# A change to a kernel

A Trainium2 kernel in Tile. Each change is traced through the code before it is run; then its result is given, and at the end why.

## The kernel

This version passes the check below. Parts that the changes do not touch are left out, as marked.

~~~python
from contextlib import ExitStack
import numpy as np
import concourse.bass as bass
import concourse.tile as tile
from concourse import mybir
from concourse._compat import with_exitstack
from concourse.masks import make_identity
F32 = mybir.dt.float32
BF16 = mybir.dt.bfloat16
I32 = mybir.dt.int32
U32 = mybir.dt.uint32
AF = mybir.ActivationFunctionType
ALU = mybir.AluOpType
AX = mybir.AxisListType
PSUM = bass.MemoryType.PSUM
DRAM = bass.MemoryType.DRAM
SP = mybir.EngineType.SP
P = 128
D = 256
KC = D // P
SEG = 512
TT = SEG // P
E = 64
F = 64
TOPK = 4
EPS = 1e-5
H = 16
HD = D // H
HPB = P // HD
GR = 32
NG = P // GR
CH = 128
CAP = 60.0
QS = 256
def bc(ap, axis, n):
    a = ap.unsqueeze(axis)
    shape = list(a.shape)
    shape[axis] = n
    return a.to_broadcast(shape)
def track(steps, lo, hi):
    return [(lo + (hi - lo) * n / len(steps), step) for n, step in enumerate(steps)]
def merge(*tracks):
    for _, step in sorted((s for t in tracks for s in t), key=lambda s: s[0]):
        step()
@with_exitstack
def hybrid_kernel(ctx: ExitStack, tc: tile.TileContext, a: dict, out: bass.AP):
    nc = tc.nc
    B, T, _ = a["x"].shape
    N = B * T
    NSEG = N // SEG
    SPB = T // SEG
    NS = a["swd"].shape[0] // P
    NPAGE = (N * TOPK + E * (P - 1)) // P
    NPAIR = (NPAGE + 1) // 2
    USUAL = [(max(E + 2 + 10 * i, (i + 1) * SEG * TOPK // P + E // 2 + 6) + 1) // 2 for i in range(NSEG)]
    def seg_dram(t, i):
        b, s = divmod(i, SPB)
        return t[b, s * SEG : (s + 1) * SEG, :].rearrange("(t p) d -> p t d", p=P)
    const = ctx.enter_context(tc.tile_pool(name="const", bufs=1))
    dram = ctx.enter_context(tc.tile_pool(name="dram", bufs=1, space=DRAM))
    psum = ctx.enter_context(tc.tile_pool(name="psum", bufs=3, space=PSUM))
    def bank(tag, name, shape=None):
        return psum.tile(shape or [P, SEG], F32, tag=tag, bufs=dict(A=4, B=3, C=1)[tag], name=name)
    ident = const.tile([P, P], F32, name="ident")
    make_identity(nc, ident)
    eps_t = const.tile([P, 1], F32, name="eps_t")
    nc.vector.memset(eps_t, EPS)
    xs = [const.tile([P, TT, D], F32, name=f"x{i}") for i in range(NSEG)]
    nc.sync.dma_start(out=xs[0], in_=seg_dram(a["x"], 0))
    ones = const.tile([P, P], BF16, name="ones")
    nc.vector.memset(ones, 1.0)
    upper = const.tile([P, P], BF16, name="upper")
# ... lines 73 to 76 left out
    experts_i = const.tile([P, E], I32, name="experts_i")
    nc.gpsimd.iota(experts_i, pattern=[[1, E]], base=0, channel_multiplier=0)
    experts = const.tile([P, E], F32, name="experts")
    nc.vector.tensor_copy(out=experts, in_=experts_i)
    none = const.tile([P, E], F32, name="none")
    nc.vector.memset(none, 0.0)
    none_b = const.tile([P, E], BF16, name="none_b")
    nc.vector.memset(none_b, 0.0)
    first_row = const.tile([P, P], BF16, name="first_row")
    nc.gpsimd.memset(first_row, 0.0)
    nc.gpsimd.memset(first_row[0:1, :], 1.0)
    pages_i = const.tile([P, 2], I32, name="pages_i")
    nc.gpsimd.iota(pages_i, pattern=[[1, 2]], base=0, channel_multiplier=2)
    pages = const.tile([P, 2], F32, name="pages")
    nc.vector.tensor_copy(out=pages, in_=pages_i)
    usual = const.tile([P, NSEG], F32, name="usual")
    for i in range(NSEG):
        nc.gpsimd.memset(usual[:, i : i + 1], 2.0 * USUAL[i])
    wr_sb = const.tile([P, KC, E], F32, name="wr_sb")
    rbias = const.tile([P, E], F32, name="rbias")
    WD = KC * 2 * F
    wx = dram.tile([E, P, WD + P], F32, name="wx")
    sent = dram.tile([NPAIR * P, 2, D], F32, name="sent")
    made = dram.tile([NPAIR * P, 2, D], F32, name="made")
    rows_sent = sent.rearrange("r j d -> (r j) d")
    rows_made = made.rearrange("r j d -> (r j) d")
    def pairs_until(i):
        return min(NPAIR, (((i + 1) * SEG * TOPK + E * (P - 1)) // P + 1) // 2)
    PACE, LAG = 2, 7.0
    big = ctx.enter_context(tc.tile_pool(name="big", bufs=1))
    def wide(n, name):
        return big.tile([P, 4 * D], F32, tag=f"wide{n}", name=name)
    def load_router():
        nc.sync.dma_start(out=wr_sb, in_=a["router_w"].rearrange("(k p) f -> p k f", p=P))
        nc.sync.dma_start(out=rbias, in_=a["router_bias"].partition_broadcast(P))
    def load_shared(what, place=wide):
        got = []
        for n, w in enumerate(("swg", "swu", "swd")):
            t = place(n, f"{what}{w}").rearrange("p (k f) -> p k f", f=a[w].shape[1])
            nc.sync.dma_start(out=t, in_=a[w].rearrange("(k p) f -> p k f", p=P))
            got.append(t)
        return got
    def clear_pages(zeros, lo, hi):
        nc.sync.dma_start(
            out=sent[lo * P : hi * P].rearrange("(c p) j d -> p c (j d)", p=P),
            in_=bc(zeros, 1, hi - lo),
        )
# ... lines 124 to 136 left out
    W, Z = 2 * CH, CH - 1
    tab = dram.tile([P, H, W], F32, name="tab")
    def layernorm(pool, tiles, i, rows=None):
        n = len(tiles)
        mv = pool.tile([P, n, 2], F32, tag="ln_mv", name=f"mv_{i}")
        for t, xt in enumerate(tiles):
            st = pool.tile([P, 6], F32, tag="ln_st", name=f"st_{i}_{t}")
            nc.vector.bn_stats(out=st, in_=xt)
            nc.vector.bn_aggr(out=mv[:, t, :], in_=st)
        rstd = pool.tile([P, n], F32, tag="ln_rstd", name=f"rstd_{i}")
        nc.scalar.activation(out=rstd, in_=mv[:, :, 1], func=AF.Sqrt, bias=eps_t)
        nc.vector.reciprocal(out=rstd, in_=rstd)
        off = pool.tile([P, n], F32, tag="ln_off", name=f"off_{i}")
# ... lines 150 to 152 left out
        where, bufs = rows or (pool, 2)
        xn = where.tile([P, n, D], F32, tag="ln_xn", bufs=bufs, name=f"xn_{i}")
# ... lines 155 to 159 left out
        return xn
    def transposed(xn, n, xnT, i):
        for k in range(KC):
            tp = bank("B", f"tp_{i}_{k}", [P, n * P])
            for t in range(n):
                nc.tensor.transpose(
                    tp[:, t * P : (t + 1) * P], xn[:, t, k * P : (k + 1) * P], ident
                )
            nc.any.tensor_copy(out=xnT[:, k, :], in_=tp)
    class Ffn:
        def __init__(self, name, pool, keep, deep):
            self.name, self.pool, self.keep = name, pool, keep
            self.deep = deep
            self.xnT, self.pick, self.turned, self.weights = {}, {}, None, None
            self.rows = (pool, 2)
            self.end, self.room = none, None
            self.upto = self.keep.tile([P, NSEG, E], F32, tag="upto", bufs=1, name=f"upto_{name}")
        def route(self, i):
            pool, nm = self.pool, f"{self.name}{i}"
            st = {}
            def norm():
                st["xn"] = layernorm(pool, [xs[i][:, t, :] for t in range(TT)], nm, self.rows)
                self.xnT[i] = self.turned(i)
                transposed(st["xn"], TT, self.xnT[i], nm)
            def logits():
                xnT = self.xnT[i]
                lp = bank("B", f"lp_{nm}", [P, TT, E])
                for t in range(TT):
                    for k in range(KC):
                        nc.tensor.matmul(
                            lp[:, t, :], lhsT=xnT[:, k, t * P : (t + 1) * P], rhs=wr_sb[:, k, :],
                            start=(k == 0), stop=(k == KC - 1),
                        )
                lg = pool.tile([P, TT, E], F32, tag="lg", name=f"lg_{nm}")
                nc.scalar.copy(out=lg, in_=lp)
                st["lg"] = lg
            def pick():
                lg = st["lg"]
                sel = pool.tile([P, TT, E], F32, tag="sel", bufs=1, name=f"sel_{nm}")
                nc.vector.tensor_add(out=sel, in0=lg, in1=bc(rbias, 1, TT))
                m8 = pool.tile([P, TT, 8], F32, tag="m8", name=f"m8_{nm}")
                ix = pool.tile([P, TT, 8], U32, tag="ix", name=f"ix_{nm}")
# ... lines 202 to 204 left out
                ixf = pool.tile([P, TT, TOPK], F32, tag="ixf", name=f"ixf_{nm}")
                nc.vector.tensor_copy(out=ixf, in_=ix[:, :, :TOPK])
                oh = pool.tile([P, TT, TOPK, E], BF16, tag="oh", bufs=1, name=f"oh_{nm}")
                nc.vector.tensor_tensor(
                    out=oh.rearrange("p t k e -> p (t k) e"), in0=bc(experts, 1, TT * TOPK),
                    in1=bc(ixf.rearrange("p t k -> p (t k)"), 2, E), op=ALU.is_equal,
                )
                st["oh"] = oh
            def rank():
                oh = st["oh"]
                rk = bank("B", f"rk_{nm}", [P, TT + 1, E])
                terms = []
                for k in range(TOPK):
                    for t in range(TT):
                        terms.append((rk[:, t, :], upper, oh[:, t, k, :]))
                        n = TT - t
                        terms.append((rk[:, t + 1 :, :], ones, bc(oh[:, t, k, :], 1, n)))
                room = bc(self.room if i else none_b, 1, TT + 1)
                nc.tensor.matmul(rk, lhsT=first_row, rhs=room, start=True, stop=False)
                for n, (o, l, r) in enumerate(terms):
                    nc.tensor.matmul(o, lhsT=l, rhs=r, start=False, stop=n + 1 == len(terms))
                st["rk"] = rk
            def place():
                rk, end = st["rk"], self.end
                total = rk[:, TT, :]
                def small(n, dt=F32):
                    return pool.tile([P, E], dt, tag=f"bk_{n}", bufs=1, name=f"{n}_{nm}")
                count = small("count", I32)
                nc.vector.tensor_scalar_add(out=count, in0=total, scalar1=float(P - 1))
                nc.vector.tensor_scalar(
                    out=count, in0=count, scalar1=P.bit_length() - 1, scalar2=None,
                    op0=ALU.logical_shift_right,
                )
# ... lines 238 to 240 left out
                nc.vector.tensor_tensor_scan(
                    out=upto, data0=none, data1=new,
                    initial=self.upto[:, i - 1, E - 1 : E] if i else 0.0, op0=ALU.add, op1=ALU.add,
                )
                nc.vector.tensor_sub(out=jump, in0=upto, in1=new)
                nc.vector.scalar_tensor_tensor(
                    out=jump, in0=jump, scalar=float(P), in1=end, op0=ALU.mult, op1=ALU.subtract
                )
                pos, far = (
                    pool.tile([P, TT, E], F32, tag=n, bufs=b, name=f"{n}_{nm}")
                    for n, b in (("pos", 2), ("far", 1))
                )
                nc.vector.scalar_tensor_tensor(
                    out=far, in0=rk[:, :TT, :], scalar=0.0, in1=bc(jump, 1, TT),
                    op0=ALU.is_ge, op1=ALU.mult,
                )
                nc.vector.tensor_add(out=far, in0=far, in1=bc(end, 1, TT))
                nc.vector.tensor_add(out=pos, in0=rk[:, :TT, :], in1=far)
                if i + 1 < NSEG:
                    nc.vector.scalar_tensor_tensor(
# ... lines 261 to 265 left out
                    self.end = pool.tile([P, E], F32, tag="bk_end", name=f"end_{nm}")
                    nc.vector.tensor_add(out=self.end, in0=end, in1=more)
                    self.room = pool.tile([P, E], BF16, tag="bk_room", name=f"room_{nm}")
# ... lines 269 to 274 left out
            def of_picked(oh, v, what):
                tmp = pool.tile([P, TT, TOPK, E], F32, tag="tmp", bufs=1, name=f"{what}t_{nm}")
                nc.vector.tensor_mul(out=tmp, in0=oh, in1=bc(v, 2, TOPK))
                got = self.keep.tile([P, TT * TOPK], F32, tag=what, name=f"{what}_{nm}")
                nc.vector.tensor_reduce(
                    out=got, in_=tmp.rearrange("p t k e -> p (t k) e"), axis=AX.X, op=ALU.add
                )
                return got
            def weigh():
                row = of_picked(st["oh"], st["pos"], "row")
                to, sl, pg = (
                    self.keep.tile([P, TT * TOPK], U32, tag=n, bufs=b, name=f"{n}_{nm}")
# ... lines 287 to 306 left out
                mx = pool.tile([P, TT], F32, tag="mx", name=f"mx_{nm}")
# ... lines 308 to 310 left out
                sm = pool.tile([P, TT], F32, tag="sm", name=f"sm_{nm}")
# ... lines 312 to 314 left out
                self.pick[i] = dict(to=to, w=w)
            def send(t):
                for k in range(TOPK):
                    c = t * TOPK + k
# ... lines 319 to 329 left out
        def shared(self, i):
            nm = f"{self.name}{i}"
            st = {}
            def up(c):
                if c == 0:
                    st["h"] = self.pool.tile([P, NS, SEG], F32, tag="sh", bufs=1, name=f"sh_{nm}")
                s = slice(c * P, (c + 1) * P)
                g, u = bank("A", f"g_{nm}_{c}"), bank("A", f"u_{nm}_{c}")
                for ps, w in ((g, self.weights[0]), (u, self.weights[1])):
                    for k in range(KC):
                        nc.tensor.matmul(
                            ps, lhsT=w[:, k, s], rhs=self.xnT[i][:, k, :],
                            start=(k == 0), stop=(k == KC - 1),
                        )
                h = st["h"][:, c, :]
                nc.scalar.activation(out=h, in_=g, func=AF.Silu)
                nc.vector.tensor_mul(out=h, in0=u, in1=h)
            def down(q):
                o = bank("C", f"o_{nm}_{q}", [P, 2, D])
                for t in range(2):
                    s = slice((2 * q + t) * P, (2 * q + t + 1) * P)
                    for c in range(NS):
                        nc.tensor.matmul(
                            o[:, t, :], lhsT=st["h"][:, c, s], rhs=self.weights[2][:, c, :],
                            start=(c == 0), stop=(c == NS - 1),
                        )
                xt = xs[i][:, 2 * q : 2 * q + 2, :]
                nc.vector.tensor_add(out=xt, in0=o, in1=xt)
            return [lambda c=c: up(c) for c in range(NS)] + [
                lambda q=q: down(q) for q in range(TT // 2)
            ]
        def plan(self):
            before = self.pool.tile([P, 2, NSEG * E], F32, tag="tmp", bufs=1, name=f"before_{self.name}")
            nc.vector.tensor_tensor(
                out=before, in0=bc(self.upto.rearrange("p s e -> p (s e)"), 1, 2),
                in1=bc(pages, 2, NSEG * E), op=ALU.is_le,
            )
            taking = self.pool.tile([P, 2], F32, tag="taking", bufs=1, name=f"taking_{self.name}")
            nc.vector.tensor_reduce(out=taking, in_=before, axis=AX.X, op=ALU.add)
            over = self.pool.tile([P, NSEG], F32, tag="over", bufs=1, name=f"over_{self.name}")
            nc.vector.tensor_tensor(out=over, in0=self.upto[:, :, E - 1], in1=usual, op=ALU.is_gt)
            some = self.pool.tile([P, 1], F32, tag="some", bufs=1, name=f"some_{self.name}")
            nc.vector.tensor_reduce(out=some, in_=over, axis=AX.X, op=ALU.add)
            self.over = self.pool.tile([P, 1], I32, tag="n_over", bufs=1, name=f"n_over_{self.name}")
            nc.vector.tensor_copy(out=self.over, in_=some)
            self.owner = self.pool.tile([P, 2], I32, tag="plan", bufs=1, name=f"owner_{self.name}")
            nc.vector.tensor_copy(out=self.owner, in_=taking)
            nc.vector.tensor_scalar(
                out=self.owner, in0=self.owner, scalar1=E - 1, scalar2=None, op0=ALU.bitwise_and
            )
        def in_order(self, arm):
            n = nc.values_load(
                self.over[0:1, 0:1], min_val=0, max_val=NSEG,
                skip_runtime_bounds_check_because="plan() counts segments",
            )
            with tc.If(n < 1) as as_usual:
                arm(lambda i: USUAL[i])
            with as_usual.Else():
                arm(pairs_until)
        def routed(self, pool, until):
            st, first, last = {}, until(0), until(NSEG - 1)
            def load(p):
                nm = f"{self.name}{p}"
                _, got = nc.values_load_multi_w_load_instructions(
                    self.owner[p : p + 1, :], engines=[SP], min_val=0, max_val=E - 1,
                    skip_runtime_bounds_check_because="place() counts at most E - 1 experts",
                )
                x = pool.tile([P, 2, D], F32, tag="rx", bufs=self.deep[0], name=f"rx_{nm}")
                w = pool.tile([P, 2, WD + P], F32, tag="rw", bufs=self.deep[0], name=f"rw_{nm}")
                nc.sync.dma_start(out=x, in_=sent[p * P : (p + 1) * P])
                for j, e in enumerate(got):
                    nc.sync.dma_start(
                        out=w[:, j], in_=wx[bass.ds(e, 1)].rearrange("e p c -> p (e c)")
                    )
                st[p] = dict(x=x, w=w)
            def up(p):
                nm, s = f"{self.name}{p}", st[p]
                tp = bank("B", f"rt_{nm}", [P, KC, 2, P])
                for j in range(2):
                    for k in range(KC):
                        nc.tensor.transpose(
                            tp[:, k, j, :], s["x"][:, j, k * P : (k + 1) * P], ident
                        )
                xT = pool.tile([P, KC, 2, P], F32, tag="rxT", bufs=2, name=f"rxT_{nm}")
                nc.vector.tensor_copy(out=xT, in_=tp)
                s["xT"] = xT
            def mid(p):
# ... lines 417 to 424 left out
                act = pool.tile([P, 2, P], F32, tag="rs", bufs=2, name=f"rs_{nm}")
                nc.scalar.activation(out=act[F:], in_=gu[:F], func=AF.Silu)
                h = pool.tile([P, 2, P], F32, tag="rh", bufs=2, name=f"rh_{nm}")
# ... lines 428 to 430 left out
            def down(p):
                nm, s = f"{self.name}{p}", st.pop(p)
                y = pool.tile([P, 2, D], F32, tag="ry", bufs=self.deep[1], name=f"ry_{nm}")
# ... lines 434 to 443 left out
                nc.scalar.dma_start(out=made[p * P : (p + 1) * P], in_=y)
            def step(p):
                if p < last:
                    load(p)
                for d, f in ((2, up), (3, mid), (4, down)):
                    if 0 <= p - d < last:
                        f(p - d)
            return track([lambda p=p: step(p) for p in range(last + 4)], 0, last + 4)
        def gather(self, i, pool, until):
            nm, s = f"{self.name}{i}", self.pick[i]
            ready = [min(until(NSEG - 1), until(i) + PACE * t) for t in range(TT)]
            got = {}
            def fetch(t):
                y = pool.tile([P, TOPK, D], F32, tag="gy", bufs=self.deep[2], name=f"gy_{nm}_{t}")
                for k in range(TOPK):
                    c = t * TOPK + k
                    nc.gpsimd.indirect_dma_start(
                        out=y[:, k, :], out_offset=None,
                        in_=rows_made[: ready[t] * 2 * P, :],
                        in_offset=bass.IndirectOffsetOnAxis(ap=s["to"][:, c : c + 1], axis=0),
                    )
                got[t] = y
            def add(t):
                for k in range(TOPK):
                    c = t * TOPK + k
                    tc.keep_in_program_order(nc.vector.scalar_tensor_tensor(
                        out=xs[i][:, t, :], in0=got[t][:, k, :], scalar=s["w"][:, c : c + 1],
                        in1=xs[i][:, t, :], op0=ALU.mult, op1=ALU.add,
                    ))
            return [lambda t=t: fetch(t) for t in range(TT)], [lambda t=t: add(t) for t in range(TT)]
        def gathers(self, pool, until):
            out = []
            for i in range(NSEG):
                at = until(i) + 3.5
                fetch, add = self.gather(i, pool, until)
                out += [track(fetch, at, at + PACE * TT), track(add, at + LAG, at + LAG + PACE * TT)]
            return out
    def stage_1(ctx: ExitStack, ffn, pf):
        pa = ctx.enter_context(tc.tile_pool(name="pa", bufs=1))
        rvk = pa.tile([P, KC, 3 * D], F32, name="rvk")
        wout = pa.tile([P, KC, D], F32, name="wout")
        w_t = pa.tile([P, KC], F32, name="w_t")
        u_t = pa.tile([P, KC], F32, name="u_t")
        nc.sync.dma_start(out=rvk, in_=a["W_rvk"].rearrange("(k p) d -> p k d", p=P))
        nc.sync.dma_start(out=w_t, in_=a["time_decay"])
        nc.sync.dma_start(out=u_t, in_=a["time_first"])
        nc.sync.dma_start(out=wout, in_=a["W_out"].rearrange("(k p) d -> p k d", p=P))
        load_router()
        ffn.weights = load_shared("f1_")
        nc.sync.dma_start(out=xs[1], in_=seg_dram(a["x"], 1))
        zeros = pa.tile([P, 2 * D], F32, name="zeros")
        nc.vector.memset(zeros, 0.0)
        done = 0
        for i in range(NSEG):
            if i > 1:
                nc.sync.dma_start(out=xs[i], in_=seg_dram(a["x"], i))
            clear_pages(zeros, done, pairs_until(i))
            done = pairs_until(i)
        w_neg = pa.tile([P, KC], F32, name="w_neg")
        nc.scalar.activation(out=w_neg, in_=w_t, func=AF.Exp)
        nc.vector.tensor_scalar_mul(out=w_t, in0=w_neg, scalar1=-1.0)
        u_cap, cap = pa.tile([P, KC], F32, name="u_cap"), pa.tile([P, 1], F32, name="cap")
        nc.vector.tensor_scalar(
            out=u_cap, in0=u_t, scalar1=-1.0, scalar2=CAP, op0=ALU.mult, op1=ALU.add
        )
        nc.vector.memset(cap, CAP)
        carry = {}
        def wkv(i):
            st = {}
            def norm():
                xn = layernorm(pf, [xs[i][:, t, :] for t in range(TT)], f"a{i}")
                st["xnT"] = pa.tile([P, KC, SEG], F32, tag="xnTa", bufs=2, name=f"xnT_a{i}")
                transposed(xn, TT, st["xnT"], f"a{i}")
            def project(hf, what):
                ps = bank("A", f"rvk_{i}_{hf}_{what}")
                lo = what * D + hf * P
                for k in range(KC):
                    nc.tensor.matmul(
                        ps, lhsT=rvk[:, k, lo : lo + P], rhs=st["xnT"][:, k, :],
                        start=(k == 0), stop=(k == KC - 1),
                    )
                return ps
            def work(tag, hf, width=SEG, bufs=2):
                return pa.tile([P, width], F32, tag=tag, bufs=bufs, name=f"{tag}_{i}_{hf}")
            def inputs(hf):
                r, v, k = work("r", hf, bufs=3), work("v", hf, bufs=3), work("k", hf)
                nc.scalar.copy(out=k, in_=project(hf, 2))
                nc.scalar.copy(out=v, in_=project(hf, 1))
                nc.scalar.activation(out=r, in_=project(hf, 0), func=AF.Sigmoid)
                st[hf] = dict(r=r, v=v, k=k)
            def start(t, hf, n, first):
                if i % SPB == 0:
                    nc.vector.memset(t[:, 0:1], first)
                else:
                    nc.vector.tensor_copy(out=t[:, 0:1], in_=carry[hf][n][:, SEG:])
                carry.setdefault(hf, {})[n] = t
            def weights(hf):
                s = st[hf]
                k = s["k"]
                o = work("o", hf, SEG + 1, bufs=3)
                start(o, hf, "o", -1e38)
                nc.vector.tensor_tensor_scan(
                    out=o[:, 1:], data0=w_t[:, hf : hf + 1].to_broadcast([P, SEG]), data1=k,
                    initial=o[:, 0:1], op0=ALU.add, op1=ALU.max,
                )
                nc.vector.tensor_sub(out=k, in0=k, in1=o[:, :SEG])
                a2, b2, c = (work(n, hf) for n in ("a2", "b2", "c"))
                nc.scalar.activation(out=a2, in_=k, func=AF.Relu, bias=w_neg[:, hf : hf + 1])
                nc.scalar.activation(
                    out=b2, in_=k, func=AF.Relu, scale=-1.0, bias=w_t[:, hf : hf + 1]
                )
                nc.scalar.activation(
                    out=c, in_=k, func=AF.Relu, scale=-1.0, bias=u_cap[:, hf : hf + 1]
                )
                nc.scalar.activation(out=a2, in_=a2, func=AF.Exp, scale=-1.0)
                nc.scalar.activation(out=b2, in_=b2, func=AF.Exp, scale=-1.0)
                nc.scalar.activation(out=c, in_=c, func=AF.Exp, scale=-1.0, bias=cap)
                s.update(a2=a2, b2=b2, c=c)
            def sums(hf):
                s = st[hf]
                v, a2, b2, c = (s[n] for n in ("v", "a2", "b2", "c"))
                p, q = (work(n, hf, SEG + 1, bufs=3) for n in "pq")
                start(q, hf, "q", 0.0)
                start(p, hf, "p", 0.0)
                nc.vector.tensor_tensor_scan(
                    out=q[:, 1:], data0=a2, data1=b2, initial=q[:, 0:1], op0=ALU.mult, op1=ALU.add
                )
                nc.vector.tensor_mul(out=b2, in0=b2, in1=v)
                nc.vector.tensor_tensor_scan(
                    out=p[:, 1:], data0=a2, data1=b2, initial=p[:, 0:1], op0=ALU.mult, op1=ALU.add
                )
                y = pa.tile([P, SEG], F32, tag=f"y{hf}", bufs=2, name=f"y_{i}_{hf}")
                num, den = a2, b2
                nc.vector.tensor_add(out=den, in0=c, in1=q[:, :SEG])
                nc.vector.reciprocal(out=den, in_=den)
                nc.vector.tensor_mul(out=num, in0=c, in1=v)
                nc.vector.tensor_add(out=num, in0=num, in1=p[:, :SEG])
                nc.vector.tensor_mul(out=num, in0=num, in1=s["r"])
                nc.vector.tensor_mul(out=y, in0=num, in1=den)
                st[f"y{hf}"] = y
            def output(h):
                op = bank("B", f"op_{i}_{h}", [P, 2, D])
                for t in range(2):
                    c0 = (2 * h + t) * P
                    for hf in range(KC):
                        nc.tensor.matmul(
                            op[:, t, :], lhsT=st[f"y{hf}"][:, c0 : c0 + P], rhs=wout[:, hf, :],
                            start=(hf == 0), stop=(hf == KC - 1),
                        )
                xt = xs[i][:, 2 * h : 2 * h + 2, :]
                nc.vector.tensor_add(out=xt, in0=op, in1=xt)
            return norm, inputs, weights, sums, output
        g16 = const.tile([H, 1], F32, name="g16")
        nc.sync.dma_start(out=g16, in_=a["gamma"])
        pw16 = pf.tile([H, W], F32, tag="lg", name="pw16")
        nc.vector.memset(pw16[:, :Z], 0.0)
# ... lines 600 to 602 left out
        while n < CH:
# ... lines 604 to 607 left out
            n *= 2
        nc.sync.dma_start(out=tab.rearrange("m h w -> h m w"), in_=bc(pw16, 1, P))
        lay_out_experts()
        tracks = []
        for i in range(NSEG):
            norm, inputs, weights, sums, output = wkv(i)
            at = 2 * i
            tracks.append([(at - 2.9, norm)])
            for hf in range(KC):
                tracks.append([
                    (at + hf - 2 + 0.1 * n, lambda f=f, hf=hf: f(hf))
                    for n, f in ((0, inputs), (10, weights), (20, sums))
                ])
# ... lines 621 to 628 left out
    def stage_2(ctx: ExitStack):
        pb = ctx.enter_context(tc.tile_pool(name="pb", bufs=1))
        pw = ctx.enter_context(tc.tile_pool(name="pw", bufs=2))
        NQ = T // QS
        CPQ = QS // CH
# ... lines 634 to 637 left out
        cols = {n: pb.tile([P, KC], F32, name=f"b_{n}") for n in ("bq", "bk", "bg", "gn_w", "gn_b")}
        for n, t in cols.items():
            nc.sync.dma_start(out=t, in_=a[n])
        bv_bc = pb.tile([P, D], F32, name="bv_bc")
        bo_3 = pb.tile([3, D], F32, name="bo_3")
        nc.sync.dma_start(out=bv_bc, in_=a["bv"].partition_broadcast(P))
        nc.sync.dma_start(out=bo_3, in_=a["bo"].partition_broadcast(3))
        bo_rows = pb.tile([3, D], BF16, name="bo_rows")
        part = pw.tile([3, D], BF16, tag="bo_part", bufs=1, name="bo_part")
        sums = pw.tile([3, D], F32, tag="bo_sums", bufs=1, name="bo_sums")
# ... lines 648 to 657 left out
        decay = pb.tile([P, H, CH], F32, name="decay")
# ... lines 659 to 662 left out
        qdec = pb.tile([P, KC, CH], F32, name="qdec")
# ... lines 664 to 671 left out
        hmask = pb.tile([P, HPB], F32, name="hmask")
# ... lines 673 to 681 left out
        odd = pb.tile([P, 2], F32, name="odd")
# ... lines 683 to 685 left out
        bq2 = pb.tile([P, KC, 2], F32, name="bq2")
        nc.vector.tensor_mul(out=bq2, in0=bc(cols["bq"], 2, 2), in1=bc(odd, 1, KC))
        stay = pb.tile([P, KC, P], F32, name="stay")
# ... lines 689 to 692 left out
        v_wide = [pb.tile([P, H // 2, 2, GR], F32, name=f"v_wide{n}") for n in range(2)]
        for t in v_wide:
            nc.gpsimd.memset(t, 0.0)
        def v_of(t):
            return bass.AP(
                tensor=t.tensor, offset=t.offset,
                ap=[list(t.ap[0]), [2 * GR, H // 2], [GR + HD, 2], [1, HD]],
            )
        hmean = pb.tile([P, HPB, HD], F32, name="hmean")
        nc.vector.tensor_scalar_mul(out=hmean, in0=bc(hmask, 2, HD), scalar1=1.0 / HD)
        def xtile(b, t):
            i, t = divmod(b * (T // P) + t, TT)
            return xs[i][:, t, :]
        def normed(b, s, what):
            xnT = pw.tile([P, KC, QS], F32, tag="xnTb", bufs=1, name=f"xnT_{what}{b}_{s}")
            tiles = [xtile(b, s * CPQ + t) for t in range(CPQ)]
            xn = layernorm(pw, tiles, f"{what}{b}_{s}")
            transposed(xn, CPQ, xnT, f"{what}{b}_{s}")
            return xnT
        def into(dst, func, bias):
            def take(m, ps):
                nc.scalar.activation(out=dst[:, m, :], in_=ps, func=func, bias=bias[:, m : m + 1])
            return take
        def project_T(take, w, xnT, name):
            for m in range(KC):
                ps = bank("B", f"{name}_{m}", [P, QS])
                for k in range(KC):
                    nc.tensor.matmul(
                        ps, lhsT=w[:, k, m * P : (m + 1) * P], rhs=xnT[:, k, :],
                        start=(k == 0), stop=(k == KC - 1),
                    )
                take(m, ps)
        def batch(b):
            retT = pb.tile([P, KC, T], F32, tag="retT", name=f"retT_{b}")
            gT = pb.tile([P, KC, T], F32, tag="gT", name=f"gT_{b}")
            seg, ch, S = {}, {}, {}
            def enter(j):
                s, jj = divmod(j, CPQ)
                nm = f"{b}_{j}"
                if jj == 0:
                    xnT = normed(b, s, "b")
                    kT = pw.tile([P, KC, QS], F32, tag="kT", bufs=1, name=f"kT_{nm}")
                    qx = pw.tile([P, KC, CPQ, 2, CH], F32, tag="qx", bufs=1, name=f"qx_{nm}")
                    qs = pw.tile([P, KC, CPQ, CH], F32, tag="qs", name=f"qs_{nm}")
                    def take_q(m, ps):
                        ps = ps.rearrange("p (c n) -> p c n", n=CH)
                        for b2 in range(2):
                            nc.scalar.activation(
                                out=qx[:, m, :, b2, :], in_=ps, func=AF.Identity,
                                scale=odd[:, b2 : b2 + 1], bias=bq2[:, m, b2 : b2 + 1],
                            )
                        nc.vector.scalar_tensor_tensor(
                            out=qs[:, m], in0=ps, scalar=cols["bq"][:, m : m + 1],
                            in1=bc(qdec[:, m, :], 1, CPQ), op0=ALU.add, op1=ALU.mult,
                        )
# ... lines 748 to 771 left out
                kd = pw.tile([P, H, HD], F32, tag="kd", name=f"kd_{nm}")
# ... lines 773 to 777 left out
                new = pw.tile([P, KC, P], F32, tag="S", name=f"S_{nm}")
# ... lines 779 to 795 left out
            def scores(j):
                sc = [bank("A", f"sc_{b}_{j}_{g}", [P, KC, 2, CH]) for g in range(NG)]
                for k in range(KC):
                    for g in range(NG):
                        r = slice(g * GR, (g + 1) * GR)
                        nc.tensor.matmul(
                            sc[g][:, k], lhsT=ch[j]["kT"][r, k, :], rhs=ch[j]["qx"][r, k],
                            start=True, stop=True,
                        )
                ch[j]["sc"] = sc
            def decayed(j, g):
                pm = pw.tile([P, KC, 2, CH], F32, tag="pm", bufs=5, name=f"pm_{b}_{j}_{g}")
                nc.vector.tensor_mul(
                    out=pm, in0=ch[j]["sc"][g],
                    in1=decay.rearrange("p (k g b) n -> p g k b n", k=KC, b=2)[:, g],
                )
                ch[j]["pm"][g] = pm
# ... lines 813 to 830 left out
            def part(j, g):
                if g == 0 and j < T // CH:
                    enter(j)
                    scores(j)
                if g == 1 and j > 0:
                    values(j - 1)
                if j < T // CH:
                    decayed(j, g)
            def stats():
                FM = 512
                mv = pw.tile([P, KC, 2], F32, tag="gmv", name=f"gmv_{b}")
                for k in range(KC):
                    st = pw.tile([P, T // FM, 6], F32, tag="gst", name=f"gst_{b}_{k}")
# ... lines 844 to 847 left out
                mean = pw.tile([P, KC], F32, tag="gmean", name=f"gmean_{b}")
                dev = pw.tile([P, KC], F32, tag="gdev", name=f"gdev_{b}")
                scale = pw.tile([P, KC], F32, tag="gscale", name=f"gscale_{b}")
# ... lines 851 to 857 left out
                nc.tensor.matmul(vp, lhsT=hm, rhs=dev, start=True, stop=True)
                nc.scalar.activation(out=scale, in_=vp, func=AF.Sqrt, bias=eps_t)
                nc.vector.reciprocal(out=scale, in_=scale)
                nc.vector.tensor_mul(out=scale, in0=scale, in1=cols["gn_w"])
                nc.vector.tensor_mul(out=mean, in0=mean, in1=scale)
                nc.vector.tensor_sub(out=mean, in0=cols["gn_b"], in1=mean)
                state.update(shift=mean, scale=scale)
            def output(s):
                shift, scale = state["shift"], state["scale"]
                c = slice(s * QS, (s + 1) * QS)
                for k in range(KC):
                    nc.scalar.activation(
                        out=retT[:, k, c], in_=retT[:, k, c], func=AF.Identity,
                        scale=scale[:, k : k + 1], bias=shift[:, k : k + 1],
                    )
                nc.vector.tensor_mul(out=gT[:, :, c], in0=retT[:, :, c], in1=gT[:, :, c])
                for t in range(s * CPQ, (s + 1) * CPQ):
                    op = bank("C", f"op_{b}_{t}", [P, D])
                    nc.tensor.matmul(op, lhsT=ones[:3, :], rhs=bo_rows, start=True, stop=False)
                    for k in range(KC):
                        nc.tensor.matmul(
                            op, lhsT=gT[:, k, t * P : (t + 1) * P], rhs=wo[:, k, :],
                            start=False, stop=(k == KC - 1),
                        )
                    xt = xtile(b, t)
                    nc.vector.tensor_add(out=xt, in0=op, in1=xt)
            return (
                [lambda j=j, g=g: part(j, g) for j in range(T // CH + 1) for g in range(NG)]
                + [stats]
                + [lambda s=s: output(s) for s in range(NQ)]
            )
        return batch
    keep = ctx.enter_context(tc.tile_pool(name="keep", bufs=NSEG))
    pf = ctx.enter_context(tc.tile_pool(name="pf", bufs=2))
    f1 = Ffn("f1_", pf, keep, (4, 2, 4))
    f2 = Ffn("f2_", pf, keep, (6, 4, 6))
    def right(name):
        return tc.tile_pool(name=name, bufs=2, side="right", reuse_waits="tile")
    BESIDE, FILL = 2, 3
    EARLY = B // 2
    BATCH = 24
    with ExitStack() as held:
        with right("turned1") as pt, ExitStack() as inner:
            f1.turned = lambda i: pt.tile([P, KC, SEG], F32, tag="xnT", bufs=3, name=f"xnT_f1_{i}")
            with ExitStack() as own:
                stage_1(own, f1, pf)
            pr = inner.enter_context(right("pr1"))
            pg = inner.enter_context(right("pg"))
            batch = stage_2(held)
            def first_layer(until):
                at = until(0) + 14
                merge(
                    f1.routed(pr, until), *f1.gathers(pg, until),
                    *(track(batch(b), at + b * BATCH, at + (b + 1) * BATCH) for b in range(EARLY)),
                )
            f1.in_order(first_layer)
        with right("turned") as pt:
            f2.turned = lambda i: pt.tile([P, KC, SEG], F32, tag="xnT", bufs=7, name=f"xnT_f2_{i}")
            f2.rows = (pt, 3)
            f2.weights = load_shared(
                "f2_", lambda n, name: pt.tile([P, 4 * D], F32, tag=f"w{n}", bufs=1, name=name)
            )
            beside = []
            for b in range(EARLY, B):
                at = (b - EARLY) * BATCH
                beside.append(track(batch(b), at, at + BATCH))
            for i in range(NSEG - SPB):
                n = i - EARLY * SPB
                at, step = (BATCH + n * BATCH / SPB, BATCH / SPB) if n >= 0 else (
                    i * BATCH / (EARLY * SPB), BATCH / (EARLY * SPB)
                )
                choose, send = f2.route(i)
                beside.append(track(choose + send, at, at + step))
                if i < BESIDE:
                    beside.append(track(f2.shared(i), at + step, at + 2 * step))
            merge(*beside)
            held.close()
            last = []
            for n, i in enumerate(range(NSEG - SPB, NSEG)):
                choose, send = f2.route(i)
                last += [
                    track(choose[:2], 0, 0.2), track(choose[2:], n + 0.2, n + 1),
                    track(send, SPB, SPB + 1),
                ]
            fill = []
            for i in range(BESIDE, BESIDE + FILL):
                fill += f2.shared(i)
            merge(*last, track(fill, 1, SPB))
            f2.plan()
            pr = held.enter_context(tc.tile_pool(name="pr2", bufs=2, reuse_waits="tile"))
            def second_layer(until):
                side, stores = [], []
                for i in range(BESIDE + FILL, NSEG - 1):
                    side += f2.shared(i)
                gathers = f2.gathers(pr, until)
                for i in range(NSEG):
                    store = lambda i=i: nc.sync.dma_start(out=seg_dram(out, i), in_=xs[i])
                    stores.append((gathers[2 * i + 1][-1][0] + 0.1, store))
                n = until(NSEG - 1)
                merge(
                    f2.routed(pr, until), *gathers, stores, track(side, 0.5, n - 4),
                    track(f2.shared(NSEG - 1), n - 3, n + 4 + LAG),
                )
            f2.in_order(second_layer)
def _columns(v):
    return np.ascontiguousarray(v.reshape(-1, P).T)
def _layout(i):
    A, Bn, F = "L0_attn_a_", "L0_attn_b_", "L0_ffn_"
    def flat(w):
        return np.ascontiguousarray(w.transpose(1, 0, 2).reshape(w.shape[1], -1))
    return {
        "x": i[A + "x"],
        "W_rvk": np.ascontiguousarray(i[A + "W_rvk"].T),
        "W_out": np.ascontiguousarray(i[A + "W_out"].T),
        "time_decay": _columns(i[A + "time_decay"]),
        "time_first": _columns(i[A + "time_first"]),
        "wq": i[Bn + "wq"],
        "wk": i[Bn + "wk"],
        "wv": i[Bn + "wv"],
        "wg_b": i[Bn + "wg"],
        "wo": i[Bn + "wo"],
        "bq": _columns(i[Bn + "bq"]),
        "bk": _columns(i[Bn + "bk"]),
        "bg": _columns(i[Bn + "bg"]),
        "gn_w": _columns(i[Bn + "gn_w"]),
        "gn_b": _columns(i[Bn + "gn_b"]),
        "bv": i[Bn + "bv"],
        "bo": i[Bn + "bo"],
        "gamma": i[Bn + "gamma"].reshape(-1, 1),
        "router_w": i[F + "router_w"],
        "router_bias": i[F + "router_bias"],
        "wg": flat(i[F + "wg"]),
        "wu": flat(i[F + "wu"]),
        "wd": i[F + "wd"].reshape(-1, D),
        "swg": flat(i[F + "swg"]),
        "swu": flat(i[F + "swu"]),
        "swd": i[F + "swd"].reshape(-1, D),
    }
def kernel(**inputs):
    import concourse.bacc as bacc
    from concourse.bass_utils import run_bass_kernel_spmd
    nc = bacc.Bacc("TRN2", target_bir_lowering=False, num_devices=1)
    arrays, args = {}, {}
    for name, v in _layout({k: np.asarray(v) for k, v in inputs.items()}).items():
        v = np.ascontiguousarray(v)
        arrays[f"in_{name}_dram"] = v
        args[name] = nc.dram_tensor(
# ... lines 1005 to 1007 left out
    out = nc.dram_tensor("out_0_dram", shape, F32, kind="ExternalOutput").ap()
# ... lines 1009 to 1013 left out
~~~

## The check

Each version is built for the chip and then run in the instruction-level simulator with its race detector on. The run must end, and the outputs must be finite and agree with the reference within bounds. A version can fail by a data race, a semaphore race, a deadlock, NaN or inf, wrong values, a read of memory that it has not written, or a refusal by the build. The simulator fills memory that was never written with NaN and refuses most reads of bytes that still belong to an earlier tile. Tile gives a tile its slot at its first write; tiles of one tag take their slots in the order in which the code first writes them, while other ready work may be reordered; a deadlock over slots is found when the kernel is built. The race detector takes semaphore waits and drains, with what follows from them, as order. Queue order serves between TensorE's matmuls and transposes, except in the row-tile case below; on another engine it does not order a compute instruction's write after an earlier compute instruction's read, whatever the distance. It also counts as data races, when nothing orders them, two engines on one PSUM bank and 32-partition quadrant, reads included; two matmuls from different row tiles of one tiling mode into one bank and quadrant; and two Pool instructions in which different Q7 cores both read or both write the same 16 partitions, the cores being counted from each operand's start partition. A wait on an engine's compute instruction covers its earlier compute instructions. Most reads of SBUF or PSUM bytes last written under another tensor's name are refused, padding included.

## Change 1, to the kernel above

~~~diff
--- before.py
+++ after.py
@@ -30,7 +30,7 @@
 GR = 32
 NG = P // GR
 CH = 128
-CAP = 60.0
+CAP = 40.0
 QS = 256
 def bc(ap, axis, n):
     a = ap.unsqueeze(axis)
@@ -211,14 +211,18 @@
                 )
                 st["oh"] = oh
             def rank():
-                oh = st["oh"]
                 rk = bank("B", f"rk_{nm}", [P, TT + 1, E])
-                terms = []
-                for k in range(TOPK):
-                    for t in range(TT):
-                        terms.append((rk[:, t, :], upper, oh[:, t, k, :]))
-                        n = TT - t
-                        terms.append((rk[:, t + 1 :, :], ones, bc(oh[:, t, k, :], 1, n)))
+                sums = pool.tile([P, TT, TOPK - 1, E], BF16, tag="tmp", bufs=1, name=f"sums_{nm}")
+                picked, lo, n = st["oh"], 0, TOPK // 2
+                while n:
+                    both = sums[:, :, lo : lo + n]
+                    with nc.allow_low_precision("0 or 1"):
+                        nc.vector.tensor_add(out=both, in0=picked[:, :, :n], in1=picked[:, :, n:])
+                    picked, lo, n = both, lo + n, n // 2
+                picked = picked[:, :, 0]
+                terms = [(rk[:, :TT, :], upper, picked)]
+                for t in range(TT):
+                    terms.append((rk[:, t + 1 :, :], ones, bc(picked[:, t, :], 1, TT - t)))
                 room = bc(self.room if i else none_b, 1, TT + 1)
                 nc.tensor.matmul(rk, lhsT=first_row, rhs=room, start=True, stop=False)
                 for n, (o, l, r) in enumerate(terms):
@@ -377,7 +381,9 @@
             nc.vector.tensor_scalar(
                 out=self.owner, in0=self.owner, scalar1=E - 1, scalar2=None, op0=ALU.bitwise_and
             )
-        def in_order(self, arm):
+        def in_order(self, arm, until=None):
+            if until:
+                return arm(until)
             n = nc.values_load(
                 self.over[0:1, 0:1], min_val=0, max_val=NSEG,
                 skip_runtime_bounds_check_because="plan() counts segments",
@@ -488,15 +494,14 @@
         nc.sync.dma_start(out=w_t, in_=a["time_decay"])
         nc.sync.dma_start(out=u_t, in_=a["time_first"])
         nc.sync.dma_start(out=wout, in_=a["W_out"].rearrange("(k p) d -> p k d", p=P))
+        for i in range(1, NSEG):
+            nc.sync.dma_start(out=xs[i], in_=seg_dram(a["x"], i))
         load_router()
         ffn.weights = load_shared("f1_")
-        nc.sync.dma_start(out=xs[1], in_=seg_dram(a["x"], 1))
         zeros = pa.tile([P, 2 * D], F32, name="zeros")
         nc.vector.memset(zeros, 0.0)
         done = 0
         for i in range(NSEG):
-            if i > 1:
-                nc.sync.dma_start(out=xs[i], in_=seg_dram(a["x"], i))
             clear_pages(zeros, done, pairs_until(i))
             done = pairs_until(i)
         w_neg = pa.tile([P, KC], F32, name="w_neg")
@@ -529,7 +534,7 @@
                 r, v, k = work("r", hf, bufs=3), work("v", hf, bufs=3), work("k", hf)
                 nc.scalar.copy(out=k, in_=project(hf, 2))
                 nc.scalar.copy(out=v, in_=project(hf, 1))
-                nc.scalar.activation(out=r, in_=project(hf, 0), func=AF.Sigmoid)
+                nc.scalar.activation(out=r, in_=project(hf, 0), func=AF.Tanh, scale=0.5)
                 st[hf] = dict(r=r, v=v, k=k)
             def start(t, hf, n, first):
                 if i % SPB == 0:
@@ -568,18 +573,28 @@
                 nc.vector.tensor_tensor_scan(
                     out=q[:, 1:], data0=a2, data1=b2, initial=q[:, 0:1], op0=ALU.mult, op1=ALU.add
                 )
+                den, inv = work("den", hf), work("inv", hf)
+                nc.vector.tensor_add(out=den, in0=c, in1=q[:, :SEG])
+                nc.scalar.activation(out=inv, in_=den, func=AF.Ln)
+                nc.scalar.activation(out=inv, in_=inv, func=AF.Exp, scale=-1.0)
                 nc.vector.tensor_mul(out=b2, in0=b2, in1=v)
                 nc.vector.tensor_tensor_scan(
                     out=p[:, 1:], data0=a2, data1=b2, initial=p[:, 0:1], op0=ALU.mult, op1=ALU.add
                 )
                 y = pa.tile([P, SEG], F32, tag=f"y{hf}", bufs=2, name=f"y_{i}_{hf}")
-                num, den = a2, b2
-                nc.vector.tensor_add(out=den, in0=c, in1=q[:, :SEG])
-                nc.vector.reciprocal(out=den, in_=den)
+                num = a2
                 nc.vector.tensor_mul(out=num, in0=c, in1=v)
                 nc.vector.tensor_add(out=num, in0=num, in1=p[:, :SEG])
-                nc.vector.tensor_mul(out=num, in0=num, in1=s["r"])
-                nc.vector.tensor_mul(out=y, in0=num, in1=den)
+                nc.vector.scalar_tensor_tensor(
+                    out=num, in0=s["r"], scalar=1.0, in1=num, op0=ALU.add, op1=ALU.mult
+                )
+                nc.vector.tensor_mul(out=den, in0=den, in1=inv)
+                nc.vector.scalar_tensor_tensor(
+                    out=inv, in0=den, scalar=2.0, in1=inv, op0=ALU.subtract, op1=ALU.mult
+                )
+                nc.vector.scalar_tensor_tensor(
+                    out=y, in0=num, scalar=-0.5, in1=inv, op0=ALU.mult, op1=ALU.mult
+                )
                 st[f"y{hf}"] = y
             def output(h):
                 op = bank("B", f"op_{i}_{h}", [P, 2, D])
@@ -890,75 +905,81 @@
     keep = ctx.enter_context(tc.tile_pool(name="keep", bufs=NSEG))
     pf = ctx.enter_context(tc.tile_pool(name="pf", bufs=2))
     f1 = Ffn("f1_", pf, keep, (4, 2, 4))
-    f2 = Ffn("f2_", pf, keep, (6, 4, 6))
     def right(name):
         return tc.tile_pool(name=name, bufs=2, side="right", reuse_waits="tile")
     BESIDE, FILL = 2, 3
-    EARLY = B // 2
     BATCH = 24
-    with ExitStack() as held:
-        with right("turned1") as pt, ExitStack() as inner:
-            f1.turned = lambda i: pt.tile([P, KC, SEG], F32, tag="xnT", bufs=3, name=f"xnT_f1_{i}")
-            with ExitStack() as own:
-                stage_1(own, f1, pf)
-            pr = inner.enter_context(right("pr1"))
-            pg = inner.enter_context(right("pg"))
+    EARLY = 3
+    turned1 = ctx.enter_context(right("turned1"))
+    def turned(pool, name, i, bufs):
+        return pool.tile([P, KC, SEG], F32, tag="xnT", bufs=bufs, name=f"xnT_{name}_{i}")
+    f1.turned = lambda i: turned(turned1, "f1", i, EARLY)
+    with ExitStack() as own:
+        stage_1(own, f1, pf)
+    def first_layer(until):
+        f2 = Ffn("f2_", pf, keep, (6, 4, 6))
+        held = ExitStack()
+        first = until(0) + 14
+        cut = until(NSEG - 1) + 4 + LAG + PACE * TT
+        with right("pr1") as pr, right("pg") as pg:
             batch = stage_2(held)
-            def first_layer(until):
-                at = until(0) + 14
-                merge(
-                    f1.routed(pr, until), *f1.gathers(pg, until),
-                    *(track(batch(b), at + b * BATCH, at + (b + 1) * BATCH) for b in range(EARLY)),
-                )
-            f1.in_order(first_layer)
+            batches = []
+            for b in range(B):
+                batches += track(batch(b), first + b * BATCH, first + (b + 1) * BATCH)
+            merge(
+                f1.routed(pr, until), *f1.gathers(pg, until), [s for s in batches if s[0] < cut]
+            )
         with right("turned") as pt:
-            f2.turned = lambda i: pt.tile([P, KC, SEG], F32, tag="xnT", bufs=7, name=f"xnT_f2_{i}")
+            f2.turned = lambda i: (
+                turned(turned1, "f2", i, EARLY) if i < EARLY else turned(pt, "f2", i, NSEG - EARLY)
+            )
             f2.rows = (pt, 3)
             f2.weights = load_shared(
                 "f2_", lambda n, name: pt.tile([P, 4 * D], F32, tag=f"w{n}", bufs=1, name=name)
             )
-            beside = []
-            for b in range(EARLY, B):
-                at = (b - EARLY) * BATCH
-                beside.append(track(batch(b), at, at + BATCH))
-            for i in range(NSEG - SPB):
-                n = i - EARLY * SPB
-                at, step = (BATCH + n * BATCH / SPB, BATCH / SPB) if n >= 0 else (
-                    i * BATCH / (EARLY * SPB), BATCH / (EARLY * SPB)
-                )
+            last = NSEG - SPB
+            done = first + (B - 1) * BATCH
+            lead = last - SPB
+            at = [cut + (done - cut) * n / lead for n in range(lead)]
+            at += [done + BATCH * n / SPB for n in range(SPB + 1)]
+            beside = [[s for s in batches if s[0] >= cut]]
+            for i in range(last):
                 choose, send = f2.route(i)
-                beside.append(track(choose + send, at, at + step))
+                beside.append(track(choose + send, at[i], at[i + 1]))
                 if i < BESIDE:
-                    beside.append(track(f2.shared(i), at + step, at + 2 * step))
+                    beside.append(track(f2.shared(i), at[i + 1], at[i + 3]))
             merge(*beside)
             held.close()
-            last = []
-            for n, i in enumerate(range(NSEG - SPB, NSEG)):
+            ending = []
+            for n, i in enumerate(range(last, NSEG)):
                 choose, send = f2.route(i)
-                last += [
+                ending += [
                     track(choose[:2], 0, 0.2), track(choose[2:], n + 0.2, n + 1),
                     track(send, SPB, SPB + 1),
                 ]
             fill = []
             for i in range(BESIDE, BESIDE + FILL):
                 fill += f2.shared(i)
-            merge(*last, track(fill, 1, SPB))
+            merge(*ending, track(fill, 1, SPB))
             f2.plan()
-            pr = held.enter_context(tc.tile_pool(name="pr2", bufs=2, reuse_waits="tile"))
-            def second_layer(until):
-                side, stores = [], []
-                for i in range(BESIDE + FILL, NSEG - 1):
-                    side += f2.shared(i)
-                gathers = f2.gathers(pr, until)
-                for i in range(NSEG):
-                    store = lambda i=i: nc.sync.dma_start(out=seg_dram(out, i), in_=xs[i])
-                    stores.append((gathers[2 * i + 1][-1][0] + 0.1, store))
-                n = until(NSEG - 1)
-                merge(
-                    f2.routed(pr, until), *gathers, stores, track(side, 0.5, n - 4),
-                    track(f2.shared(NSEG - 1), n - 3, n + 4 + LAG),
-                )
-            f2.in_order(second_layer)
+            with tc.tile_pool(name="pr2", bufs=2, reuse_waits="tile") as pr:
+                f2.in_order(
+                    lambda u: second_layer(f2, pr, u), pairs_until if until is pairs_until else None
+                )
+    def second_layer(f2, pr, until):
+        side, stores = [], []
+        for i in range(BESIDE + FILL, NSEG - 1):
+            side += f2.shared(i)
+        gathers = f2.gathers(pr, until)
+        for i in range(NSEG):
+            store = lambda i=i: nc.sync.dma_start(out=seg_dram(out, i), in_=xs[i])
+            stores.append((gathers[2 * i + 1][-1][0] + 0.1, store))
+        n = until(NSEG - 1)
+        merge(
+            f2.routed(pr, until), *gathers, stores, track(side, 0.5, n - 4),
+            track(f2.shared(NSEG - 1), n - 3, n + 4 + LAG),
+        )
+    first_layer(pairs_until)
 def _columns(v):
     return np.ascontiguousarray(v.reshape(-1, P).T)
 def _layout(i):
~~~

### Trace

1. Hunks in diff order.
   - `CAP` 60 → 40: feeds `u_cap` and the `cap` tile.
   - `rank`: sums the four one-hots in a new BF16 tile `sums` (`pf`, tag `tmp`, bufs 1); 5 terms replace 32 on PSUM `rk`.
   - `in_order`: optional `until` skips the `tc.If`.
   - `stage_1`: `xs[1..]` loads move ahead of the router and shared-weight loads.
   - `inputs`: Tanh with scale 0.5 replaces Sigmoid.
   - `sums(hf)`: new tags `den` and `inv` in `pa`; reciprocal becomes Ln, Exp and one Newton step.
   - Pools and schedule: `turned1` outlives stage 1 and serves `f2` for i < 3; `pt` holds the other `xnT`; all batches form one list split at `cut`; both layers run with `pairs_until`, without an If.

2. Sizes. `NPAIR` must fit 128 partitions of `owner`, and `range(2, 5)` plus `track(fill, 1, SPB)` fit B=4, T=1024: SPB=2, NSEG=8, N=4096. Then NPAGE=(16384+8064)//128=191 and NPAIR=96. The shape is inferred, because the input lines are not printed.

3. `rank` trips. n=2: `both = sums[:, :, 0:2]` from `oh[:, :, :2]` and `oh[:, :, 2:]`, each [P,4,2,64]. n=1: `both = sums[:, :, 2:3]` from slots 0 and 1. Then n=0. Every byte read is written first and input and output are disjoint. `picked[:, :, 0]` is [P,4,64]. Top-4 indices are distinct, so values are 0 or 1, exact in BF16.
   Term one covers `rk[:, :4]` (256 columns); t=0 adds to `rk[:, 1:5]` with 4 copies, t=3 to `rk[:, 4:5]` with 1. The `start=True` matmul covers all 5×64 columns first, so later terms accumulate. The totals match the 32 old terms.

4. Can tag `tmp` with one buffer lock up? `sums` takes 4·3·64·2=1536 B, under the 4096 B of the `of_picked` tile. Its last reader is `rank`'s matmuls; `weigh` writes the next `tmp`. `oh` is also bufs 1, written in `pick` and read in `weigh`, so segments already cannot overlap between those steps. The wait is always on an earlier instruction.

5. wkv arithmetic. Sigmoid(x)=0.5(1+tanh(x/2)); `num` becomes (r+1)·num. `inv`≈1/den; `den`=den·inv; `inv`=(den−2)·inv; y=num·(−0.5)·inv = 0.5·num·(2−den·inv)·inv. Signs and factors agree.
   Range: at the first token o=−1e38, so k−o≈1e38, c=exp(40)≈2.4e17, q=0: den is positive and about 2^58. Later q holds a term near 1 and at most about T terms, so Ln sees no zero or overflow. Exp's error near 165 ULP, which the Trainium skill reports for `exp`, is squared away by the Newton step. Capping c at e^40 matters only where c already dominates q.

6. In-place use there. `den` is written by VectorE, read by ScalarE Ln, then overwritten by `tensor_mul(out=den, ...)`, which itself needs `inv` after both activations; the order follows from data. `num = a2` is overwritten after both scans have read a2. `den` no longer aliases b2, so b2 stays available to the p scan. No aliasing fault arises.

7. The moved `xs` loads write whole tiles before any `norm`, each once; only queue order changes.

8. `first_layer(pairs_until)`: pairs_until(0)=(10176//128+1)//2=40, (1)=48, (7)=96. `until is pairs_until` holds, so layer two calls `arm(until)` directly. This is the old Else arm, which bounds any routing. `clear_pages` covers up to 96.
   Gather of segment i is emitted at until(i)+3.5; by then the steps through until(i)+3 have emitted `down(until(i)-1)`, so `rows_made[: ready[t] * 2 * P]` is written. Last trip: 99.5 against the final step 99.

9. Does a batch read `xs` before its adds? first=54, cut=96+4+7+8=115. A batch has 9·4+1+4=41 steps over 24, 0.585 each. Batch 0: j=0 at 54, adds at 50.5 and 52.5; j=2 at 58.7, adds by 56.5; j=4 at 63.4, adds of segment 1 at 58.5 and 60.5; j=6 at 68, adds 62.5 and 64.5. Middle: batch 1's j=4 at 87, segment 3 done at 80.5. Batch 3 starts at 126, segment 7 done at 112.5. All adds precede their readers in program order and lie before `cut`.

10. `f2.route` against batches. done=126, lead=4: at=115, 117.75, 120.5, 123.25, 126, 138, 150. Segments 0–3 need batches 0 and 1, over by 102. Segments 4 and 5 start at 126 and 138, when batch 2 is over. `held.close()` precedes routing of 6 and 7, after batch 3. `at[i + 3]` for i=1 is at[4], in range. `shared(0)` begins at at[1], after its norm. Splitting batch 2 at 115 keeps its own order.

11. `turned1` slots: f2 tiles 0, 1, 2 follow f1's eight tiles in three slots and wait only on earlier f1 readers. `pt` has 5 slots for tiles 3–7, so none waits. The `upto` tag (bufs 1) passes from f1 to f2 after f1's last use, which is earlier code.

12. PSUM interleaving. `scores` takes all four A banks, and a `shared` `up` between parts needs a bank that a later `decayed` frees. `decayed` depends only on `scores` and a `pm` slot, not on `up`, so it is ready work that can be issued while `up` waits. `rk` held across a batch's B tiles is freed by `place`, likewise independent of those tiles. No cycle closes.

13. Space. Layer-one phase: turned1 12288 + pr1 32768 + pg 16384 = 61440 beside pb and pw, all unchanged. New beside phase: 12288 + 20480 + 12288 + 12288 = 57344 beside the same pools, 4096 less than that accepted phase. Last phase: the same 57344 plus pr2 71680 without pb and pw, whose printed tiles are about 76500; also lower. Stage 1 gains 8192 for `den` and `inv`; pa's printed tiles come to about 82 KB, against 61440+76500 in layer one. No new peak.
    Right pools nest: turned1 outermost, pr1 and pg closed before `turned`; pb and pw close before pr2 opens.

14. Removed If blocks: what ordered layer one's DMAs against layer two? `sent`, `made` and the `keep` tiles are Tile tiles, so their dependencies become waits. `send` is partly left out, so its exact rows are not judged; its reads and writes still pass through these tiles. `place`, `stats` and the route tracks of `stage_1` are unseen and not edited.

15. Weighing. No fault is met on the printed lines. The riskiest new access is a batch or route reading `xs` in the merged schedule; step 9's 63.4 against 60.5 and step 10's 126 boundary close it. What remains is a slot cycle from the denser interleaving or an unseen builder limit. The forecast is a pass.

Verdict before the run: it passes the check (chance of passing: 76 in 100).

### Result

The version passed the check.

## Why change 1 passed

A near version deadlocked:

~~~text
DeadlockException: Deadlock detected!
Tile xn_f2_3_9521 (needed by I-9522, InstActivation from kernel.py::156) is waiting for a slot of tag 'ln_xn' of pool 'turned' (bufs=3); all of that tag's slots are held by xn_f2_0_8536, xn_f2_1_8879, xn_f2_2_9244.
Tile to_f2_0_8672 (needed by I-8675, InstTensorCopy from kernel.py::293) is waiting for a slot of tag 'to' of pool 'keep' (bufs=8); all of that tag's slots are held by to_f1_0_663, to_f1_1_1025, to_f1_2_1387, to_f1_3_1749, to_f1_4_2111, to_f1_5_2448, to_f1_6_2703, to_f1_7_2904.
[cut]
~~~

From that version to this one:

~~~diff
--- before.py
+++ after.py
@@ -980,5 +980,5 @@
             track(f2.shared(NSEG - 1), n - 3, n + 4 + LAG),
         )
-    f1.in_order(first_layer)
+    first_layer(pairs_until)
 def _columns(v):
     return np.ascontiguousarray(v.reshape(-1, P).T)
~~~

The riskiest place is the `keep` pool, opened with `bufs=NSEG`. The message gives tag 'to' 8 slots, and both `f1` and `f2` write eight tiles under it, so `to_f2_0` needs a slot that an `f1` tile has given up.

A tile is given up only after all its accessors (the Tile rule). The printed readers of an `f1` tile are the gathers, through `ap=s["to"][:, c : c + 1]`.

The near version called `f1.in_order(first_layer)`. That traces `first_layer` twice: once in `arm(lambda i: USUAL[i])` and once in `arm(pairs_until)` under `Else`. Since `first_layer` now also builds `f2` and routes it, `to_f2_0` is written in the first arm while the `Else` arm's gathers, later in the code, still read all of `to_f1_0` to `to_f1_7`. Those slots cannot come free before the first arm ends, and that arm needs one. The message names exactly these eight holders. `xn_f2_3` is likely stuck behind it: the three 'ln_xn' holders probably wait for sends that need `to`; `send` is partly left out.

`first_layer(pairs_until)` traces the body once. The last `f1` fetch falls before `cut`, and `f2.route` starts at `cut`, so every slot is freed by earlier code. The original kernel kept `f2.route` outside `first_layer`, after both arms.

On a chip. No chip run of this version is shown, and a pass in the simulator leaves that open.

The trace in hindsight. The forecast was right, but the deciding slot check was missed. Step 1 noted that both layers run without the If, and step 14 asked what the removed blocks had ordered, yet only about DMAs. Step 11 checked `turned1`, `pt` and `upto`, not tag 'to' of `keep`, where eight `f2` tiles reuse eight `f1` slots.

Step 2 has one false number: "(16384+8064)//128=191". E * (P - 1) is 64·127=8128, and (16384+8128)//128 is still 191, so NPAIR=96 stands. Step 2 inferred the shape; the message's bufs=8 and its holders `to_f1_0` to `to_f1_7` fit NSEG=8, but do not settle B=4.

Step 13's "about 76500" is too high. With the tiles marked `bufs=1` counted once, the printed tiles of `pb` and `pw` come to about 67000 bytes. Then 61440 plus 67000 lies slightly under 57344 plus 71680, so "also lower" does not follow from the printed lines; that the build accepted the space is what settles it. Step 14 calls `place` and `stats` unseen, but both are printed in part.

The pass settles the slot cycle left open in step 15, since the build would have found it, and, for the simulator, the left-out parts named in step 14.

To carry over. When code that writes new tiles of a shared tag moves inside a body traced once per `If`/`Else` arm, check whether the other arm still reads the tiles that hold that tag's slots.
